# A change to a kernel

A Trainium2 kernel in Tile for eight cores. Each change is traced through the code before it is run; then its result is given, and at the end why.

## The inputs

From the reference program:

~~~python
kernel_name = 'mk_audio_tower_d1_tok_aud1d512_r4_cd9c0c'
~~~

The reference program's inputs, by name, type and shape, before any split over the cores:

~~~text
x: bfloat16 [4, 20000]
L0_tok_W: bfloat16 [48, 128]
L0_tok_b: bfloat16 [128]
L0_tok_effective_scale: bfloat16 [1]
L0_attn_q_real: bfloat16 [128]
L0_attn_q_imag: bfloat16 [128]
L0_attn_k_real: bfloat16 [128]
L0_attn_k_imag: bfloat16 [128]
L0_attn_v_real: bfloat16 [128]
L0_attn_v_imag: bfloat16 [128]
L0_ffn_W_router: bfloat16 [128, 8]
L0_ffn_W1: bfloat16 [8, 128, 512]
L0_ffn_b1: bfloat16 [8, 512]
L0_ffn_W2: bfloat16 [8, 512, 128]
L0_ffn_b2: bfloat16 [8, 128]
~~~

## The kernel

This version passes the check below.

~~~python
import re
import numpy as np
import ml_dtypes
import concourse.bass as bass
from concourse import mybir
F32 = mybir.dt.float32
BF16 = mybir.dt.bfloat16
ALU = mybir.AluOpType
ACT = mybir.ActivationFunctionType
AX = mybir.AxisListType
P = 104
HALF = 416
NK = 832
D = 128
E = 8
EPS = 1e-5
ORDER = """
Q V0 qc0a V1 qc1 S00 vc0 S01 mx00 S11 S10 vc1 mx01 vc2 W1 hc3 S21 W1 mx11 S20 W1 mc0 mx10 NT0 W1 nc0a mx21 W1
T01 W1 mc1 ex01 mx20 T00 ex00 NT1 mc2 S31 nc1a NT2 PV0 mx31 nc2a T10 rec0 T11 ac0 ex10 T21 S30 bs0 ex11 x2_0
T20 mx30 ex21 PV1 ag0 ex20 mc3 ln0 NT3 rec1 PV2 nc3a sd0 ac1 rs0 XP0 bs1 x2_1 T30 xc0v T31 ag1 rec2 ex30 F00
ac2 lg0 ln1 F01 ra0 rl00a x2_2 bs2 rb0 sd1 ag2 rc0 rl01a F02 XP1 rd0 G00 ex31 xc1v re0 F03 lg1 rs1 rf0 rl02a
G01 rg0 PV3 cb0 ra1 rl03a st00 F04 rb1 ln2 G02 st01 sd2 rl04a F10 rc1 rec3 G03 st02 rd1 rl10a F05 ac3 XP2 st03
G04 rs2 x2_3 rl05a re1 F11 xc2v rf1 ctp0 G10 st04 rl11a cb1 F06 rg1 bs3 G05 ctc0 st10 rl06a F12 ag3 lg2 st05
G11 rl12a ra2 F07 rb2 G06 ln3 st11 rl07a F13 rc2 bp0 st06 G12 sd3 rl13a ba0 F14 G07 st12 rd2 rl14a F20 re2 G13
st07 rs3 rl20a F15 rf2 rg2 G14 cb2 st13 rl15a F21 XP3 G20 st14 rl21a F16 xc3v ctp1 st20 lg3 G15 rl16a ra3 F17
ctc1 st15 G21 rl17a F22 rb3 G16 st21 rl22a F23 rc3 bp1 st16 G17 rd3 rl23a ba1 F24 G22 re3 st17 rl24a F30 rf3
st22 G23 cb3 rl30a rg3 F25 G24 st23 rl25a F31 G30 st24 rl31a F26 G25 st30 rl26a F32 ctp2 st25 G31 rl32a F33
G26 st31 ctc2 rl33a F27 G32 st26 rl27a F34 bp2 st32 G33 rl34a ba2 F35 G27 st33 rl35a F36 st27 G34 rl36a ctp3
F37 st34 ctc3 G35 rl37a G36 st35 bp3 ba3 G37 st36 st37
"""
def input_shard_spec():
    return {"x": (("core_a", "core_b"), None)}
def _consts():
    n = np.arange(128)
    th = 2 * np.pi * (np.outer(n, n) % 128) / 128
    c = np.cos(th) / np.sqrt(128)
    s = np.sin(th) / np.sqrt(128)
    return np.concatenate([c, s], axis=1).astype(ml_dtypes.bfloat16)
I32 = mybir.dt.int32
def bc(ap, n):
    return bass.AP(ap.tensor, ap.offset, [*ap.ap, [0, n]])
def bc_mid(ap, n):
    a = list(ap.ap)
    return bass.AP(ap.tensor, ap.offset, [a[0], [0, n], *a[1:]])
def kernel(tc, ins, outs):
    nc = tc.nc
    v, sc, te, gp = nc.vector, nc.scalar, nc.tensor, nc.gpsimd
    with (
        tc.sbuf_pool(name="w", bufs=1) as w,
        tc.sbuf_pool(name="work", bufs=4) as wk,
        tc.psum_pool(name="ph", bufs=2) as ph,
        tc.psum_pool(name="py", bufs=2) as py,
        tc.psum_pool(name="pa", bufs=4) as pa,
        tc.manual_schedule(),
    ):
        body(tc, nc, v, sc, te, gp, ins, outs[0], w, wk, ph, py, pa)
def body(tc, nc, v, sc, te, gp, ins, out, w, wk, ph, py, pa):
    x = ins["x"]
    fil_src = {nm: ins["L0_attn_" + nm][:].unsqueeze(1) for nm in
               ["q_real", "k_real", "v_real", "q_imag", "k_imag", "v_imag"]}
    ident = w.tile([128, 128], BF16, name="ident")
    gp.memset(ident[:], 0.0)
    gp.affine_select(out=ident[:], in_=ident[:], compare_op=ALU.not_equal, fill=1.0, base=0,
                     pattern=[[-1, 128]], channel_multiplier=1)
    xr = w.tile([P, 2, 120], BF16, name="xr")
    x_ap = x[:, :]
    nc.sync.dma_start(out=xr[:], in_=bass.AP(x_ap.tensor, x_ap.offset, [[96, P], [9984, 2], [1, 120]]))
    wa = w.tile([49, D], BF16, name="wa")
    sc.dma_start(out=wa[0:48, :], in_=ins["L0_tok_W"][:, :])
    nc.sync.dma_start(out=wa[48:49, :], in_=ins["L0_tok_b"][:].unsqueeze(0))
    cst = w.tile([128, 256], BF16, name="cst")
    cdr = nc.inline_tensor(_consts(), name="consts_k")
    sc.dma_start(out=cst[:], in_=cdr[:, :])
    cm, sm = cst[:, 0:128], cst[:, 128:256]
    es = w.tile([P, 1], BF16, name="es")
    gp.dma_start(out=es[:], in_=bass.AP(ins["L0_tok_effective_scale"][:].tensor, 0, [[0, P], [1, 1]]))
    filb = w.tile([128, 6], BF16, name="filb")
    for i, nm in enumerate(["q_real", "k_real", "v_real", "q_imag", "k_imag", "v_imag"]):
        eng = (nc.sync, nc.sync, gp, sc, nc.sync, gp)[i]
        eng.dma_start(out=filb[:, i : i + 1], in_=fil_src[nm])
    wr = w.tile([128, E], BF16, name="wr")
    gp.dma_start(out=wr[:], in_=ins["L0_ffn_W_router"][:, :])
    wrl = w.tile([128, E], BF16, name="wrl")
    wr_ap = ins["L0_ffn_W_router"][:, :]
    gp.dma_start(out=wrl[:], in_=bass.AP(wr_ap.tensor, 127 * E, [[0, 128], [1, E]]))
    b2 = w.tile([128, D], BF16, name="b2")
    gp.memset(b2[:], 0.0)
    cbt = w.tile([P, 4, 128], BF16, name="cbt")
    gp.memset(cbt[:], 0.0)
    gp.dma_start(out=b2[0:E, :], in_=ins["L0_ffn_b2"][:, :])
    w1 = w.tile([128, E, 512], BF16, name="w1")
    w1l = w.tile([127, E, 512], BF16, name="w1l")
    w2 = w.tile([128, E, 4, D], BF16, name="w2")
    w1_ap = ins["L0_ffn_W1"][:, :, :]
    nc.sync.dma_start(out=w1[127:128, :, :], in_=ins["L0_ffn_b1"][:, :].unsqueeze(0))
    for g in range(4):
        es_ = slice(2 * g, 2 * g + 2)
        nc.sync.dma_start(out=w1[0:127, es_, :], in_=w1_ap[es_, 0:127].rearrange("e c h -> c e h"))
        nc.sync.dma_start(
            out=w1l[:, es_, :],
            in_=bass.AP(w1_ap.tensor, 2 * g * 65536 + 127 * 512, [[0, 127], [65536, 2], [1, 512]]),
        )
    for g in range(4):
        es_ = slice(2 * g, 2 * g + 2)
        nc.sync.dma_start(
            out=w2[:, es_], in_=ins["L0_ffn_W2"][:, :, :][es_].rearrange("e (k p) c -> p e k c", p=128)
        )
    fz = w.tile([128, 512], BF16, name="fz")
    v.memset(fz[:], 0.0)
    pidv = v.partition_id() % 2
    segT = w.tile([49, NK], BF16, name="segT")
    v.memset(segT[:], 1.0)
    segS = w.tile([128, 896], BF16, name="segS")
    v.memset(segS[:], 0.0)
    bmat = w.tile([128, 128], BF16, name="bmat")
    v.memset(bmat[:], 0.0)
    wv = w.tile([128, D], BF16, name="wv")
    v.memset(wv[:], 0.0)
    vv = w.tile([128, 7, 132], BF16, name="vv")
    v.memset(vv[:, 0:6, 128:129], 1.0)
    v.memset(vv[:, 6, :], 0.0)
    v.memset(vv[0:64, 6, 128:129], 1.0)
    x2 = w.tile([P, 4, D], BF16, name="x2")
    gp.memset(segS[64:65, :], 1.0)
    zt = w.tile([P, 4, 128], BF16, name="zt")
    gp.memset(zt[:], 0.0)
    tie = w.tile([P, E], F32, name="tie")
    for e in range(E):
        gp.memset(tie[:, e : e + 1], e * 1e-6)
    epst = w.tile([P, 1], F32, name="epst")
    gp.memset(epst[:], EPS)
    wt = pa.tile([128, 512], F32, name="warm", tag="t")
    def warm(n, cols=512):
        for _ in range(n):
            te.matmul(wt[:, 0:cols], fz[:, 0:128], fz[:, 0:cols], start=True, stop=True)
    def filler(n):
        f = ph.tile([128, 512], F32, name="fillt", tag="t")
        for _ in range(n):
            te.matmul(f[:], fz[:, 0:128], fz[:], start=True, stop=True)
    warm(6)
    tt = w.tile([P, 6], F32, name="tt")
    sc.activation(tt[:, 0:1], es[:], ACT.Tanh)
    wsum = w.tile([49, 2], F32, name="wsum")
    wmu = w.tile([49, 2], BF16, name="wmu")
    wc = w.tile([49, D], BF16, name="wc")
    v.tensor_reduce(wsum[:, 0:1], wa[:], AX.X, ALU.add)
    v.tensor_scalar(wsum[:, 1:2], wsum[:, 0:1], 1.0 / D, None, ALU.mult)
    v.tensor_scalar(wc[:], wa[:], wsum[:, 1:2], None, ALU.subtract)
    for h in range(2):
        ps = ph.tile([48, HALF], BF16, name="pseg", tag="t")
        for j in range(4):
            te.transpose(ps[:, j * P : (j + 1) * P], xr[:, h, 24 * j : 24 * j + 48], ident[0:P, 0:P])
        if h == 0:
            v.tensor_copy(segT[0:48, 0:HALF], ps[:])
        else:
            sc.copy(segT[0:48, HALF:NK], ps[:])
    ps = py.tile([128, 49], BF16, name="pwt", tag="t")
    te.transpose(ps[:], wc[:], ident[0:49, 0:49])
    warm(1, 320)
    wct = w.tile([128, 49], BF16, name="wct")
    v.tensor_copy(wct[:], ps[:])
    v.tensor_copy(wmu[:, 0:1], wsum[:, 1:2])
    v.tensor_tensor(wmu[:, 1:2], wsum[:, 1:2], wmu[:, 0:1], ALU.subtract)
    v.tensor_tensor(tt[:, 1:2], tt[:, 0:1], tt[:, 0:1], ALU.mult)
    v.tensor_scalar(tt[:, 3:4], tt[:, 0:1], 0.0, 2.0, ALU.is_ge, ALU.mult)
    v.tensor_scalar(tt[:, 1:2], tt[:, 1:2], 1e-30, None, ALU.max)
    v.tensor_scalar(tt[:, 3:4], tt[:, 3:4], 1.0, None, ALU.subtract)
    v.reciprocal(tt[:, 2:3], tt[:, 1:2])
    zp = [ph.tile([P, 4, D], F32, name=f"zp{h}", tag="t") for h in range(2)]
    mp = pa.tile([P, 8, 2], F32, name="mp", tag="t")
    st = w.tile([P, 14, 8], F32, name="st")
    SS, U2, MEAN, VAR, EU, Y, A, S_, H, UN, TH, MM, R, RU = (st[:, i, :] for i in range(14))
    gm = w.tile([P, 3, 8], F32, name="gm")
    gown = w.tile([P, 3, 4], F32, name="gown")
    junk = w.tile([P, 4, D], BF16, name="junk")
    bn = w.tile([P, 4, 6], F32, name="bn")
    bq = w.tile([P, 4, 2], F32, name="bq")
    for h in range(2):
        for j in range(4):
            i = 4 * h + j
            te.matmul(zp[h][:, j, :], segT[:, i * P : (i + 1) * P], wa[:], start=True, stop=True)
        for k in range(4):
            if h == 0:
                sc.activation(junk[:, k, :], zp[0][:, k, :], ACT.Square, accum_out=SS[:, k : k + 1])
            else:
                v.bn_stats(bn[:, k, :], zp[1][:, k, :])
    pcs = py.tile([128, 2, 49], F32, name="pcsw", tag="t")
    te.matmul(pcs[:, 0, :], cm, wct[:], start=True, stop=True)
    te.matmul(pcs[:, 1, :], sm, wct[:], start=True, stop=True)
    for i in range(8):
        te.matmul(mp[:, i, :], segT[:, i * P : (i + 1) * P], wmu[:], start=True, stop=True)
    pidt = te.partition_id() % 2
    t1 = w.tile([128, 2, 49], F32, name="t1")
    t2 = w.tile([128, 2, 49], F32, name="t2")
    sc.copy(t1[:], pcs[:])
    sc.copy(t2[:, 0, :], pcs[:, 1, :])
    sc.mul(t2[:, 1, :], pcs[:, 0, :], -1.0)
    y = w.tile([128, 2, 3, 49], BF16, name="yfil")
    yt = w.tile([128, 2, 3, 98], F32, name="yt")
    for fs in (slice(0, 2), slice(2, 3)):
        n = fs.stop - fs.start
        for i, t in enumerate((t1, t2)):
            gp.tensor_tensor(yt[:, i, fs], bc_mid(t[:].rearrange("p a b -> p (a b)"), n),
                             bc(filb[:, 3 * i + fs.start : 3 * i + fs.stop], 98), ALU.mult)
        gp.tensor_tensor(
            y[:, :, fs].rearrange("p a f n -> p f a n"), yt[:, 0, fs].rearrange("p f (a n) -> p f a n", a=2),
            yt[:, 1, fs].rearrange("p f (a n) -> p f a n", a=2), ALU.add)
    wrp = w.tile([128, E], BF16, name="wrp")
    gp.tensor_tensor(wrp[:], wr[:], wrl[:], ALU.subtract)
    for e in range(E):
        gp.tensor_tensor(w1[0:127, e, :], w1[0:127, e, :], w1l[:, e, :], ALU.subtract)
    warm(7)
    bm = bn[:, :, 1:6:3]
    v.scalar_tensor_tensor(bq[:], bm, 64.0, bm, ALU.mult, ALU.mult)
    v.tensor_tensor(bq[:], bq[:], bn[:, :, 2:6:3], ALU.add)
    v.tensor_reduce(SS[:, 4:8], bq[:], AX.X, ALU.add)
    v.tensor_scalar(U2, SS, tt[:, 1:2], 1e-30, ALU.mult, ALU.max)
    v.tensor_reduce(MEAN, mp[:], AX.X, ALU.add)
    v.tensor_scalar(Y.bitcast(I32), U2.bitcast(I32), -0.5, 1597463007.0, ALU.mult, ALU.add)
    v.tensor_scalar(tt[:, 2:3], tt[:, 2:3], EPS, None, ALU.mult)
    v.tensor_tensor(A, Y, U2, ALU.mult)
    v.tensor_tensor(tt[:, 4:5], tt[:, 0:1], tt[:, 3:4], ALU.mult)
    v.tensor_tensor(S_, A, Y, ALU.mult)
    v.tensor_tensor(VAR, MEAN, MEAN, ALU.mult)
    v.tensor_scalar(H, S_, 0.375, -1.25, ALU.mult, ALU.add)
    v.scalar_tensor_tensor(VAR, SS, 1.0 / D, VAR, ALU.mult, ALU.subtract)
    v.tensor_tensor(H, H, S_, ALU.mult)
    v.tensor_scalar(EU, U2, tt[:, 2:3], None, ALU.mult)
    v.scalar_tensor_tensor(UN, H, 1.875, A, ALU.add, ALU.mult)
    sc.activation(TH, UN, ACT.Tanh)
    sc.preload_act_table_set("natural_log_exp_and_others")
    v.scalar_tensor_tensor(RU, H, 1.875, Y, ALU.add, ALU.mult)
    ps = py.tile([128, 2, 49], F32, name="ppq", tag="t")
    te.matmul(ps[:], cm, y[:, 0, 0:2, :], start=True, stop=False)
    te.matmul(ps[:], sm, y[:, 1, 0:2, :], start=False, stop=True)
    pqk = w.tile([128, 2, 49], BF16, name="pqk")
    v.tensor_copy(pqk[:], ps[:])
    warm(1)
    pbm = py.tile([49, 49], F32, name="pb", tag="t")
    te.matmul(pbm[:], pqk[:, 0, :], pqk[:, 1, :], start=True, stop=True)
    pwv = py.tile([49, D], F32, name="pwv", tag="t")
    te.matmul(pwv[:], y[:, 0, 2, :], cm, start=True, stop=False)
    te.matmul(pwv[:], y[:, 1, 2, :], sm, start=False, stop=True)
    sc.copy(wv[0:49, :], pwv[:])
    Y2, A2, S2, H2, VM, YM = (w.tile([P, 8], F32, name=f"ch{i}")[:] for i in range(6))
    v.scalar_tensor_tensor(VM, TH, 0.996, VAR, ALU.min, ALU.mult)
    v.tensor_scalar(MM, TH, 0.996, tt[:, 3:4], ALU.min, ALU.mult)
    v.scalar_tensor_tensor(VM, TH, 0.996, VM, ALU.min, ALU.mult)
    G = gm[:, 0, :]
    v.scalar_tensor_tensor(G, RU, tt[:, 4:5], MM, ALU.mult, ALU.mult)
    v.tensor_tensor(VM, VM, EU, ALU.add)
    v.tensor_tensor(gm[:, 1, :], G, MEAN, ALU.mult)
    v.tensor_scalar(Y2.bitcast(I32), VM.bitcast(I32), -0.5, 1597463007.0, ALU.mult, ALU.add)
    v.tensor_scalar(gm[:, 2, :], gm[:, 1, :], -1.0, None, ALU.mult)
    v.tensor_tensor(A2, Y2, VM, ALU.mult)
    v.tensor_tensor(YM, Y2, MM, ALU.mult)
    v.tensor_tensor(S2, A2, Y2, ALU.mult)
    v.tensor_copy(gown[:], gm[:].rearrange("p a (h j) -> p a h j", h=2)[:, :, bass.ds(pidv, 1), :]
                  .rearrange("p a o j -> p a (o j)"))
    v.tensor_scalar(H2, S2, 0.375, -1.25, ALU.mult, ALU.add)
    v.tensor_scalar(bmat[0:49, 0:49], pbm[:], float(1.0 / np.sqrt(128.0)), None, ALU.mult)
    v.tensor_tensor(H2, H2, S2, ALU.mult)
    v.scalar_tensor_tensor(R, H2, 1.875, YM, ALU.add, ALU.mult)
    zown = ph.tile([P, 4, D], F32, name="zown", tag="t")
    for j in range(4):
        te.matmul(zown[:, j, :], segT[:, bass.ds(pidt * HALF + j * P, P)], wa[:], start=True, stop=True)
    warm(5)
    hres = w.tile([P, 4, D], F32, name="hres")
    def t_hc(j):
        sc.activation(hres[:, j, :], zown[:, j, :], ACT.Identity, bias=gown[:, 2, j : j + 1],
                      scale=gown[:, 0, j : j + 1])
    ws = w.tile([P, 2, 4, 49], BF16, name="ws")
    xb = xr[:]
    r4 = R.rearrange("p (h j) -> p h j", h=2)
    t_hc(0)
    t_hc(1)
    sc.copy(ws[:, :, :, 48], r4)
    t_hc(2)
    for h in range(2):
        xwin = bass.AP(xb.tensor, xb.offset + 120 * h, [xb.ap[0], [24, 4], [1, 48]])
        v.tensor_tensor(ws[:, h, :, 0:48], xwin, bc(r4[:, h, :], 48), ALU.mult)
    for h in range(2):
        ps = pa.tile([49, HALF], BF16, name="pseg2", tag="t")
        for j in range(4):
            te.transpose(ps[:, j * P : (j + 1) * P], ws[:, h, j, :], ident[0:P, 0:P])
        if h == 0:
            sc.copy(segS[0:49, 0:HALF], ps[:])
            sc.copy(segS[0:49, NK:896], ps[:, 0:64])
        else:
            v.tensor_copy(segS[0:49, HALF:NK], ps[:])
    qt = w.tile([128, HALF], BF16, name="qt")
    x2T = w.tile([128, 4, P], BF16, name="x2T")
    acc = w.tile([P, 4, D], F32, name="acc")
    CC = w.tile([P, 4, E], F32, name="cc")
    ct = w.tile([128, 4, P], BF16, name="ct")
    rt = w.tile([P, 4, 4, E], F32, name="rt")
    sm_ = w.tile([P, 4, 16], F32, name="small")
    pt, sb = {}, {}
    def t_Q():
        pt["Q"] = ph.tile([128, HALF], F32, name="qp", tag="t")
        te.matmul(pt["Q"][:], bmat[:], segS[:, bass.ds(pidt * HALF, HALF)], start=True, stop=True)
    def t_qc(k, eng="ACT"):
        cols = slice(0, P) if k == 0 else slice(P, HALF)
        copy(eng, qt[:, cols], pt["Q"][:, cols])
    def t_V(g):
        vp = pt["V", g] = py.tile([128, 4, D], F32, name="vp", tag="t")
        for i in range(4 if g == 0 else 3):
            c = 4 * g + i
            te.matmul(vp[:, i, :], segS[:, c * 128 : (c + 1) * 128], wv[:], start=True, stop=True)
    def t_vc(k):
        if k == 0:
            sc.copy(vv[:, 0:4, 0:D], pt["V", 0][:])
        elif k == 1:
            sc.copy(vv[:, 4:6, 0:D], pt["V", 1][:, 0:2, :])
        else:
            sc.copy(vv[0:64, 6, 0:D], pt["V", 1][0:64, 2, :])
    nmx = w.tile([P, 4, 2], F32, name="nmx")
    def t_S(j, h):
        s = pt["S", j, h] = pa.tile([P, HALF], F32, name="s", tag="t")
        te.matmul(s[:], qt[:, j * P : (j + 1) * P], segS[:, h * HALF : (h + 1) * HALF], start=True, stop=True)
    def t_mx(j, h):
        v.tensor_reduce(nmx[:, j, h : h + 1], pt["S", j, h][:], AX.X, ALU.max, negate=True)
    def t_mc(j):
        v.tensor_tensor(zt[:, j, 64:65], nmx[:, j, 0:1], nmx[:, j, 1:2], ALU.min)
    def t_NT(j):
        nt = pt["NT", j] = pa.tile([128, P], F32, name="nt", tag="t")
        te.matmul(nt[:], zt[:, j, :], ident[0:P, 0:P], start=True, stop=True)
    def copy(eng, o, i):
        if eng == "ACT":
            sc.copy(o, i)
        else:
            v.tensor_copy(o, i)
    def t_nc(j, eng="ACT"):
        copy(eng, qt[64:65, j * P : (j + 1) * P], pt["NT", j][64:65, :])
    def t_T(j, b):
        sT = pt["T", j, b] = pa.tile([128, 4, 128], F32, name="sT", tag="t")
        for i in range(4 - b):
            c = 4 * b + i
            te.matmul(sT[:, i, 0:P], segS[:, c * 128 : (c + 1) * 128], qt[:, j * P : (j + 1) * P],
                      start=True, stop=True)
    def t_ex(j, b):
        if ("pT", j) not in sb:
            sb["pT", j] = wk.tile([128, 7, P], BF16, name="pT")
        sc.activation(sb["pT", j][:, 4 * b : 7 if b else 4, :], pt["T", j, b][:, 0 : 4 - b, 0:P], ACT.Exp)
    def t_PV(j):
        op = pt["PV", j] = pa.tile([P, 129], F32, name="op", tag="t")
        for c in range(7):
            te.matmul(op[:], sb["pT", j][:, c, :], vv[:, c, 0:129], start=c == 0, stop=c == 6)
    def col(j, k, n=1):
        return sm_[:, j, k : k + n]
    def t_rec(j):
        v.reciprocal(col(j, 0), pt["PV", j][:, 128:129])
    def t_ac(j):
        v.scalar_tensor_tensor(acc[:, j, :], pt["PV", j][:, 0:D], col(j, 0), hres[:, j, :], ALU.mult, ALU.add)
    def t_bs(j):
        v.bn_stats(col(j, 1, 6), acc[:, j, :])
    def t_ag(j):
        v.bn_aggr(col(j, 7, 2), col(j, 1, 6))
    def t_ln(j):
        sc.activation(col(j, 9), col(j, 8), ACT.Ln, bias=epst[:, 0:1])
    def t_rs(j):
        sc.activation(col(j, 10), col(j, 9), ACT.Exp, scale=-0.5)
    def t_x2(j):
        gp.tensor_copy(x2[:, j, 0:127], acc[:, j, 0:127])
    def t_sd(j):
        sc.activation(x2[:, j, 127:128], col(j, 9), ACT.Exp, scale=0.5)
    def t_XP(j):
        pt["XP", j] = pa.tile([128, P], BF16, name="xp", tag="t")
        te.transpose(pt["XP", j][:], x2[:, j, :], ident[0:P, 0:P])
    def t_xc(j, eng="DVE"):
        copy(eng, x2T[:, j, :], pt["XP", j][:])
    def t_lg(j):
        pt["lg", j] = pa.tile([P, E], F32, name="lg", tag="t")
        te.matmul(pt["lg", j][:], x2T[:, j, :], wrp[:], start=True, stop=True)
    def t_ra(j):
        v.scalar_tensor_tensor(rt[:, j, 0], pt["lg", j][:], col(j, 10), tie[:], ALU.mult, ALU.subtract)
    def t_rb(j):
        v.max(rt[:, j, 1], rt[:, j, 0])
    def t_rc(j):
        v.tensor_scalar(rt[:, j, 2], rt[:, j, 0], rt[:, j, 1, 0:1], None, ALU.subtract)
    def t_rd(j):
        sc.activation(rt[:, j, 2], rt[:, j, 2], ACT.Exp)
    def t_re(j):
        v.scalar_tensor_tensor(rt[:, j, 3], rt[:, j, 0], rt[:, j, 1, 1:2], rt[:, j, 2], ALU.is_ge, ALU.mult,
                               accum_out=col(j, 11))
    def t_rf(j):
        v.reciprocal(col(j, 12), col(j, 11))
    def t_rg(j):
        v.tensor_scalar(CC[:, j], rt[:, j, 3], col(j, 12), col(j, 10), ALU.mult, ALU.mult)
    def t_cb(j):
        gp.tensor_scalar(cbt[:, j, 0:E], rt[:, j, 3], col(j, 12), None, ALU.mult)
    def t_ctp(j):
        pt["ct", j] = pa.tile([128, P], BF16, name="ctp", tag="t")
        te.transpose(pt["ct", j][:], cbt[:, j, :], ident[0:P, 0:P])
    def t_ctc(j):
        sc.copy(ct[:, j, :], pt["ct", j][:])
    def t_bp(j):
        pt["bp", j] = pa.tile([P, D], F32, name="bp", tag="t")
        te.matmul(pt["bp", j][:], ct[:, j, :], b2[:], start=True, stop=True)
    def t_ba(j):
        v.scalar_tensor_tensor(acc[:, j, :], pt["bp", j][:], gown[:, 1, j : j + 1], acc[:, j, :], ALU.add, ALU.add)
    fin = w.tile([P, 4, D], BF16, name="fin")
    def t_F(j, e):
        f = pt["F", j, e] = ph.tile([128, HALF], F32, name="hps", tag="t")
        for k in range(4):
            te.matmul(f[:, k * P : (k + 1) * P], w1[:, e, k * 128 : (k + 1) * 128], x2T[:, j, :],
                      start=True, stop=True)
    def t_rl(j, e, eng="ACT"):
        h = sb["h", j, e] = wk.tile([128, HALF], BF16, name="ht", bufs=4)
        if eng == "ACT":
            sc.activation(h[:], pt["F", j, e][:], ACT.Relu)
        else:
            v.tensor_scalar(h[:], pt["F", j, e][:], 0.0, None, ALU.max)
    def t_G(j, e):
        yp = pt["G", j, e] = py.tile([P, D], F32, name="yp", tag="t")
        for k in range(4):
            te.matmul(yp[:], sb["h", j, e][:, k * P : (k + 1) * P], w2[:, e, k, :], start=k == 0, stop=k == 3)
    def t_st(j, e):
        v.scalar_tensor_tensor(fin[:, j, :] if e == E - 1 else acc[:, j, :], pt["G", j, e][:],
                               CC[:, j, e : e + 1], acc[:, j, :], ALU.mult, ALU.add)
    tasks = dict(
        hc=t_hc, Q=t_Q, qc=t_qc, V=t_V, vc=t_vc, S=t_S, mx=t_mx, mc=t_mc, NT=t_NT, nc=t_nc, T=t_T, ex=t_ex, PV=t_PV,
        rec=t_rec, ac=t_ac, bs=t_bs, ag=t_ag, ln=t_ln, rs=t_rs, sd=t_sd, x2_=t_x2, XP=t_XP, xc=t_xc, lg=t_lg, ra=t_ra,
        rb=t_rb, rc=t_rc, rd=t_rd, re=t_re, rf=t_rf, rg=t_rg, cb=t_cb, ctp=t_ctp, ctc=t_ctc, bp=t_bp, ba=t_ba,
        F=t_F, rl=t_rl, G=t_G, st=t_st,
    )
    every = w.tile([P, 8, 4, D], BF16, name="every")
    o = out[:, :, :].rearrange("b (h p j) d -> p (b h) j d", h=2, j=4)
    with tc.collective(replica_groups=[list(range(8))], shared_outs=[every[:]], sems=4) as cc:
        recv = cc.sems
        for word in ORDER.split():
            name, args, eng = re.fullmatch(r"([A-Za-z]+(?:2_)?)(\d*)([av]?)", word).groups()
            kw = {"eng": {"a": "ACT", "v": "DVE"}[eng]} if eng else {}
            if name == "W":
                filler(int(args))
                continue
            tasks[name](*(int(c) for c in args), **kw)
            if name == "st" and args[1] == "7":
                j = int(args[0])
                inc = cc.remote_dma_broadcast_einops(
                    every[:, :, j, :], fin[:, j, :], remote_sem=recv[j], repeat="R p f -> S p R f"
                )
                cc.wait_inc(recv[j], inc, acquire=[every[:, :, j, :]])
                if j % 2 == 1:
                    nc.sync.dma_start(out=o[:, :, j - 1 : j + 1, :], in_=every[:, :, j - 1 : j + 1, :])
~~~

## The check

Each version is built for the chip and then run in the instruction-level simulator with its race detector on. The run must end, and the outputs must be finite and agree with the reference within bounds. A version can fail by a data race, a semaphore race, a deadlock, NaN or inf, wrong values, a read of memory that it has not written, or a refusal by the build. The simulator fills memory that was never written with NaN and refuses most reads of bytes that still belong to an earlier tile. Tile gives a tile its slot at its first write; tiles of one tag take their slots in the order in which the code first writes them, while other ready work may be reordered; a deadlock over slots is found when the kernel is built.

## Change 1, to the kernel above

~~~diff
--- before.py
+++ after.py
@@ -15,18 +15,18 @@
 E = 8
 EPS = 1e-5
 ORDER = """
-Q V0 qc0a V1 qc1 S00 vc0 S01 mx00 S11 S10 vc1 mx01 vc2 W1 hc3 S21 W1 mx11 S20 W1 mc0 mx10 NT0 W1 nc0a mx21 W1
-T01 W1 mc1 ex01 mx20 T00 ex00 NT1 mc2 S31 nc1a NT2 PV0 mx31 nc2a T10 rec0 T11 ac0 ex10 T21 S30 bs0 ex11 x2_0
-T20 mx30 ex21 PV1 ag0 ex20 mc3 ln0 NT3 rec1 PV2 nc3a sd0 ac1 rs0 XP0 bs1 x2_1 T30 xc0v T31 ag1 rec2 ex30 F00
-ac2 lg0 ln1 F01 ra0 rl00a x2_2 bs2 rb0 sd1 ag2 rc0 rl01a F02 XP1 rd0 G00 ex31 xc1v re0 F03 lg1 rs1 rf0 rl02a
-G01 rg0 PV3 cb0 ra1 rl03a st00 F04 rb1 ln2 G02 st01 sd2 rl04a F10 rc1 rec3 G03 st02 rd1 rl10a F05 ac3 XP2 st03
-G04 rs2 x2_3 rl05a re1 F11 xc2v rf1 ctp0 G10 st04 rl11a cb1 F06 rg1 bs3 G05 ctc0 st10 rl06a F12 ag3 lg2 st05
-G11 rl12a ra2 F07 rb2 G06 ln3 st11 rl07a F13 rc2 bp0 st06 G12 sd3 rl13a ba0 F14 G07 st12 rd2 rl14a F20 re2 G13
-st07 rs3 rl20a F15 rf2 rg2 G14 cb2 st13 rl15a F21 XP3 G20 st14 rl21a F16 xc3v ctp1 st20 lg3 G15 rl16a ra3 F17
-ctc1 st15 G21 rl17a F22 rb3 G16 st21 rl22a F23 rc3 bp1 st16 G17 rd3 rl23a ba1 F24 G22 re3 st17 rl24a F30 rf3
-st22 G23 cb3 rl30a rg3 F25 G24 st23 rl25a F31 G30 st24 rl31a F26 G25 st30 rl26a F32 ctp2 st25 G31 rl32a F33
-G26 st31 ctc2 rl33a F27 G32 st26 rl27a F34 bp2 st32 G33 rl34a ba2 F35 G27 st33 rl35a F36 st27 G34 rl36a ctp3
-F37 st34 ctc3 G35 rl37a G36 st35 bp3 ba3 G37 st36 st37
+Q V1 qc0v qc1 V0 vc1 S00 hc3 S21 mx00 S20 vc0 S10 S30 mx21 vc2 S31 S01 mx10 mx01 W1 mx20 S11 W1 mc0 mx30 NT0
+nc0a mc2 mx31 NT2 T00 nc2a mx11 ex00 T01 T21 mc3 T20 ex01 mc1 W1 ex21 NT1 PV0 ex20 nc1v W1 rec0 T10 ac0 PV2
+ex10 bs0 x2_0 T11 ag0 W1 rec2 ex11 ac2 NT3 W1 ln0 bs2 x2_2 PV1 nc3a sd0 rs0 ag2 XP0 T30 ln2 rec1 xc0v T31 rs2
+ac1 ex30 F00 F01 bs1 x2_1 ex31 lg0 ag1 rl00a ra0 PV3 rb0 ln1 rc0 rl01a F05 rec3 G00 rd0 ac3 sd1 F02 rs1 rl05a
+re0 G01 bs3 x2_3 XP1 rf0 rl02a ag3 F03 rg0 cb0 xc1v ln3 st00 F04 sd2 rl03a ctp0 lg1 st01 XP2 G02 ctc0 ra1
+rl04a F12 xc2v rb1 G03 st02 sd3 rl12a bp0 rc1 F10 st03 G04 rd1 ba0 rs3 rl10a F11 re1 G05 st04 rl11a lg2 XP3
+rf1 F14 st05 cb1 xc3a G10 rg1 rl14a F13 ra2 st10 G11 rl13a rb2 F16 rc2 G12 st11 rl16a F15 st12 ctp1 G13 rd2
+rl15v ctc1 F21 G14 st13 rl21a bp1 lg3 F20 re2 st14 G15 rl20a ba1 F26 rf2 G16 st15 rl26a cb2 F22 rg2 G20 st16
+rl22a ctp2 ra3 F06 st20 G21 ctc2 rb3 rl06a F23 rc3 G22 st21 rl23a bp2 F30 st22 G06 rd3 ba2 rl30a F31 re3 G23
+st06 rl31a F17 rf3 st23 G30 cb3 rl17a rg3 F24 G31 st30 rl24a F25 st31 G17 rl25a F32 st17 G24 rl32a F33 st24
+G25 rl33a F34 st25 G32 rl34a F35 st32 G33 rl35a F07 st33 G34 rl07a ctp3 F36 st34 G35 ctc3 rl36a F27 st35 G07
+rl27a bp3 F37 st07 G26 ba3 rl37a G27 st26 st27 G36 G37 st36 st37
 """
 def input_shard_spec():
     return {"x": (("core_a", "core_b"), None)}
@@ -316,7 +316,7 @@
             sc.copy(vv[0:64, 6, 0:D], pt["V", 1][0:64, 2, :])
     nmx = w.tile([P, 4, 2], F32, name="nmx")
     def t_S(j, h):
-        s = pt["S", j, h] = pa.tile([P, HALF], F32, name="s", tag="t")
+        s = pt["S", j, h] = (ph if j in (0, 1,) else pa).tile([P, HALF], F32, name="s", tag="t")
         te.matmul(s[:], qt[:, j * P : (j + 1) * P], segS[:, h * HALF : (h + 1) * HALF], start=True, stop=True)
     def t_mx(j, h):
         v.tensor_reduce(nmx[:, j, h : h + 1], pt["S", j, h][:], AX.X, ALU.max, negate=True)
~~~

### Trace

1. The diff, hunk by hunk. Hunk 1 replaces `ORDER`. It reorders every task, and it changes engines (`qc0v`, `nc1v`, `xc3a`, `rl15v`), the place of fillers `W1`, and the order in which `st` words with second digit 7 occur. It touches pools `ph` (2), `py` (2), `pa` (4), tags `pT` and `ht` (4 each), `acc`, `fin`, `every` and the `recv` semaphores. Hunk 2 moves `S` tiles of j = 0 and 1 from `pa` to `ph`, same shape [104, 416] F32, 1664 bytes, one bank.

2. `ph` at the start. The tiles in order are zp0, zp1, zown, Q, S00, S10, S01, W, S11, W. S00 needs the bank of `zown` or that of Q; `zown`'s last reader `hc3` stands after S00 in `ORDER`. Can that lock? `hc3` is on ACT, behind `qc1` and `vc1`, which need only Q and V1. Both of those precede S00 on PE. `hc3` also needs `gown` and `zown`, already produced. PE waits at S00, ACT proceeds, and there is no cycle. S10 takes a bank that `hc3` or `mx00` frees, both written before it. S01 takes S00's after `mx00`, the filler takes S10's after `mx10`, S11 has `mx01` written before it, and the filler that follows `mc1` has `mx11` before it.

3. `pa`, four slots. S21, S20, S30, S31 replace warm, mp and the two pseg2 tiles. NT0 follows `mx21`, NT2 follows `mx20`, T00 follows `mx30`, T01 follows `mx31`. T21 follows `nc0a`, T20 `nc2a`, NT1 `ex00`, PV0 `ex01`. T10 follows `ex21`, PV2 `ex20`, T11 `nc1v`, and NT3 follows `rec0` and `ac0`. PV1 follows `ex10`, XP0 follows `rec2` and `ac2`, T30 `ex11`, T31 `nc3a`, lg0 `ac1`, PV3 `xc0v`, XP1 `ex30`, ctp0 `ex31`. The end behaves alike: ctp2 follows `xc3a`, ctp3 `ba1`, bp3 `ra3`. Each reuse has its reader written earlier.

4. Softmax data. `t_mc` reads both columns of `nmx`: mc0 follows mx00 and mx01, mc2 follows mx21 and mx20, mc3 follows mx30 and mx31, mc1 follows mx10 and mx11. Row 64 of `qt` is overwritten by `t_nc`; were all scores taken first? S10, S11, S20, S21, S30 and S31 precede `nc1v`, `nc2a` and `nc3a` respectively, and every T(j) follows nc(j). `ex21` comes before `ex20`; `if ("pT", j) not in sb` creates the tile at whichever comes first. PV2 follows both.

5. Engine changes. `nc1v` copies PSUM partition 64 to SBUF partition 64 with one PSUM input on VectorE. `qc0v` is the same kind, `rl15v` is a `tensor_scalar` max on a PSUM source, and `xc3a` is a ScalarE copy of a bf16 PSUM tile. The PSUM page of the Trainium skill permits both engines to read PSUM at any dtype, so these are legal.

6. V1 before V0. `t_V(1)` fills three columns, `vc1` reads 0:2, `vc2` reads 2, and V0 is read by `vc0`. `py` next holds G00 and G01, after `vc2`. From then on each G has the `st` of the tile two before it already written, for example G02 after st00 and G27 after st07.

7. `ht`, four slots. Order of `rl`: 00, 01, 05, 02, 03, 04, 12, 10, and so on; order of G: 00, 01, 02, 03, 04, 05, 10. If slots rotated strictly, `rl12a` would want the slot of h05, `F11` would want the `hps` bank read by `rl12a`, and G05 follows F11 on PE: a cycle. But slots are taken from a pool of free ones, so the live count matters. At rl12a live are 05, 04, 12. In the middle, at rl26a: 21, 20, 26. Late, with h26 held long: at rl07a 26, 35, 07; at rl27a 26, 36, 27; at rl37a 36, 27, 37. The peak is three of four, so no wait closes a cycle.

8. `ph` for F: F05 follows rl00a, F02 rl01a, F03 rl05a, F04 rl02a, F12 rl03a, F21 rl16a, F37 rl36a. All F(j, e) follow xc(j). Nothing stays blocked there.

9. Accumulation. For each j the seven terms st(j,0..6) and ba(j) must precede st(j,7), which writes `fin`. For j = 1: st10 to st16 and ba1 precede st17. For j = 0: st06 stands after G23, ba0 early, st07 late. For j = 2: st26 st27. For j = 3: st36 st37 with ba3 before. The sums are complete.

10. The order of the last terms. The new string has `F32 st17 G24` long before `F37 st07 G26`, then `st26 st27` and `st36 st37`. So j comes as 1, 0, 2, 3, where before it was 0, 1, 2, 3. What depends on that? The loop tail does:
`if j % 2 == 1: nc.sync.dma_start(out=o[:, :, j - 1 : j + 1, :], in_=every[:, :, j - 1 : j + 1, :])`.

11. Run it. First hit, word `st17`: j = 1, broadcast of `fin[:, 1, :]` into `every[:, :, 1, :]`, `cc.wait_inc(recv[1], ..., acquire=[every[:, :, 1, :]])`, then the DMA reads `every[:, :, 0:2, :]`. Column 0 of `every` has no writer so far: no memset exists, and the only writer is the broadcast of j = 0, traced at `st07`. Second hit, `st07`: broadcast and wait on recv[0], j % 2 is 0, no output DMA. Then j = 2 has none, and j = 3 stores columns 2:4. Column 0 is thus stored only once, before its data is sent.

12. Could reordering save it? The read is traced before the write, so dependency tracking gives read then write and never the reverse. On this core the DMA waits for recv[1] alone. About a dozen F and G tasks lie between st17 and st07, so peers' column 0 data would normally arrive later still. Peers' writes into column 0 are not ordered by recv[1] against this read, so a race also exists there. The read of the empty bytes is the earlier event.

13. Weighing. Slots, banks, softmax order and sums hold. The certain fault is the output DMA at `st17`, reading `every[:, :, 0, :]`, which nothing has written. The forecast is a refusal for reading memory never written. A race report against the peers' later j = 0 writes is another face of the same fault.

Verdict before the run: it reads memory that it has not written, or goes out of bounds (chance of passing: 3 in 100).

### Result

The version read memory that it had not written, or went out of bounds.

~~~text
concourse.bass_interp.WorkerFailure: Worker process crashed during simulation: 2 (exit code 1), 4 (exit code 1), 5 (exit code 1), 6 (exit code 1), 7 (exit code 1), 8 (exit code 1)
Worker 2 raised RuntimeError: Attempt to read data for sbuf tensor every_388 (id: 63) accessed memory that's partially uninitialized
(The other workers' errors are in this exception's `raised`, and on stderr.)
~~~

## Trying a fix

Step 11 found it. Worker 2's `every_388` is the gather tile; the partially uninitialized read is the `nc.sync.dma_start` traced at `st17`, before `st07` sends column 0. The store must follow its pair's later broadcast, so its condition is mended and the new `ORDER` kept.

~~~diff
--- before.py
+++ after.py
@@ -442,4 +442,5 @@
                 )
                 cc.wait_inc(recv[j], inc, acquire=[every[:, :, j, :]])
-                if j % 2 == 1:
-                    nc.sync.dma_start(out=o[:, :, j - 1 : j + 1, :], in_=every[:, :, j - 1 : j + 1, :])
+                if j in (0, 3):
+                    b = j - j % 2
+                    nc.sync.dma_start(out=o[:, :, b : b + 2, :], in_=every[:, :, b : b + 2, :])
~~~

The last words come as j = 1, 0, 2, 3. The stores now stand at j = 0 for columns 0:2 and at j = 3 for 2:4, so each follows both `acquire` declarations of its pair and waits for both counts. Each output column is still stored once, and no slot or bank changes. The build had already passed, so slots hold; what remains is a fault at run time that the crash hid, which seems unlikely. Chance of passing: 91 in 100.

The patched version passed the check.

The run confirms that the program, with the store moved, meets the check, and with it the forecast that slots still hold; the patched version was not run on a chip. The patch cures the fault: each pair is stored once both its counts are declared. The new `ORDER` stays whole. Given up is the early slot of the first store. One store per j, under every `st` word ending in 7, would also serve and could send column 1 at `st17`.

## Why change 1 failed

Here `wait_inc` executes nothing; it makes later accesses of its acquired buffer wait. The rule comes from the code and from how `wait_inc` acts. Before the change, the words `st07`, `st17`, `st27`, `st37` declared both receives ahead of each store.

A chip would be harmed (not run): column 0 goes to `out` once, in a store that nothing makes wait for `recv[0]`, and `st07` stores nothing, so stale bytes could remain there.

The trace in hindsight. Steps 10 and 11 decided it, and both hold.

Step 2 is false in "The tiles in order are zp0, zp1, zown, Q": two `pseg` tiles of `ph` come first. What matters from S00 onward does not change, since both `pseg` tiles are read before `zown` is written.

Step 7's peak of three live `ht` tiles holds on recount. It rested on free slots being taken from a pool, which the failing run supports, as its build finished, and the patched version keeps the same order.

The result settles that the uninitialized read is met first. The race named in step 12 was not reported; in the patched version each store follows both receives.

To carry over. When a task order is reshuffled, check each action hung on a particular index, such as a store of two columns at odd j: every column it reads must have its receive declared before that action.
